# A change to a kernel

A Trainium2 kernel in raw Bass. Each change is traced through the code before it is run; then its result is given, and at the end why.

## The inputs

The reference program's inputs, by name, type and shape:

~~~text
x: float32 [64, 32, 512]
ctx_1024: float32 [64, 257, 512]
mask_Bx1x1xS2_fk0: float32 [64, 1, 1, 257]
L0_xattn_Wq: float32 [512, 512]
L0_xattn_bq: float32 [512]
L0_xattn_Wk: float32 [512, 512]
L0_xattn_bk: float32 [512]
L0_xattn_Wv: float32 [512, 512]
L0_xattn_bv: float32 [512]
L0_xattn_Wo: float32 [512, 512]
L0_xattn_bo: float32 [512]
L0_attn_in_proj_w: float32 [512, 2048]
L0_attn_conv_w: float32 [1024, 1, 4]
L0_attn_conv_b: float32 [1024]
L0_attn_x_proj_w: float32 [1024, 33]
L0_attn_dt_w: float32 [1024]
L0_attn_dt_b: float32 [1024]
L0_attn_A_log: float32 [1024, 16]
L0_attn_D: float32 [1024]
L0_attn_out_proj_w: float32 [1024, 512]
L0_ffn_w1: float32 [2048, 512]
L0_ffn_b1: float32 [2048]
L0_ffn_w2: float32 [512, 2048]
L0_ffn_b2: float32 [512]
~~~

## The kernel

This version passes the check below. Parts that the changes do not touch are left out, as marked.

~~~python
from contextlib import ExitStack
import concourse.bass as bass
import numpy as np
from concourse import mybir
P = 128
ALU = mybir.AluOpType
ACT = mybir.ActivationFunctionType
AX = mybir.AxisListType
F32 = mybir.dt.float32
BF16 = mybir.dt.bfloat16
B, S, D = 64, 32, 512
KEYS = 257
H, DEPTH = 16, 32
DI, NS, TAPS = 1024, 16, 4
FF = 2048
DC, IC, FC = D // P, DI // P, FF // P
# ... lines 17 to 27 left out
def wait(engine, semaphore, value):
    if isinstance(value, int) and value <= 0:
        return
    engine.wait_ge(semaphore, value)
def perceiver_kernel(nc, x, ctx_kv, mask, Wq, bq, Wk, bk, Wv, bv, Wo, bo, Win, conv_w, conv_b, Wx,
# ... lines 33 to 42 left out
    with ExitStack() as ctx:
        def sem(name):
            return ctx.enter_context(nc.semaphore(name))
        bank = [ctx.enter_context(nc.psum_tensor(f"bank{i}", [P, 512], F32)) for i in range(8)]
        def keep(name, shape, dt=F32):
            return ctx.enter_context(nc.sbuf_tensor(name, shape, dt))
        idf = keep("idf", [P, P])
# ... lines 50 to 62 left out
        win_sb = sb("win_sb", [P, DC, 2 * DI])
        wx_sb = sb("wx_sb", [P, IC, 2 * NS + 1])
        wout_sb = sb("wout_sb", [P, IC, D])
# ... lines 66 to 72 left out
        xn2T = sb("xn2T", [P, DC, P])
# ... lines 74 to 76 left out
        zs = sb("zs", [P, IC, P])
# ... lines 78 to 84 left out
        xD = sb("xD", [P, IC, P])
        stats = sb("stats", [P, 3, 12])
        ln_out = sb("ln_out", [P, D])
# ... lines 88 to 131 left out
        xblk = sd("xblk", [P, DC, TB])
        hq = sd("hq", [P, 2, FC, P], BF16)
# ... lines 134 to 139 stand in the diff
        w2q = h_sb[:, 0:2, :].rearrange("p a b -> p (a b)").bitcast(BF16).rearrange("p (j f) -> p j f", f=FF)
        tail = w1qT[:, :, :].rearrange("p a b -> p (a b)").bitcast(F32).rearrange("p (n d) -> p n d", d=D)
# ... lines 142 to 175 left out
        k_copied = sem("k_copied")
# ... lines 177 to 180 left out
        scored = sem("scored")
# ... lines 182 to 201 left out
        xn2T_copied = sem("xn2T_copied")
        in_psum = sem("in_psum")
        xpad_ready = sem("xpad_ready")
# ... lines 205 to 212 left out
        dtrow_psum = sem("dtrow_psum")
        dtrow_copied = sem("dtrow_copied")
# ... lines 215 to 219 left out
        scan_step = sem("scan_step")
# ... lines 221 to 228 left out
        tail_kept = sem("tail_kept")
        tail_gated = sem("tail_gated")
        y_ready = sem("y_ready")
        out_psum = sem("out_psum")
        x2_ready = sem("x2_ready")
# ... lines 234 to 269 left out
        CHAIN = [(0, 0), (0, 1), (0, 2)]
        for c in range(1, IC):
# ... lines 272 to 347 stand in the diff
                    part.out_rows(PREV)
# ... lines 349 to 356 stand in the diff
                    part.ffn_prefetch()
            part.gate(LAST, IC - 1)
            part.out_part(LAST, IC - 1)
# ... lines 360 to 366 left out
        def schedule(part, engine):
# ... lines 368 to 386 left out
            def interval(ta, tm, to, more):
                here, front, back = ta is not None, tm is not None, to is not None
                for b in range(BT):
                    following = here and (b < BT - 1 or more)
                    g = ta * BT + b if here else None
                    keys = DC * (g + 2) if following else 0
# ... lines 393 to 401 left out
                    if b == 0 and front:
                        part.x1_write(tm)
                        part.mamba_norm(tm)
# ... lines 405 to 407 left out
                    if here:
                        part.scores(g, ta, b, to)
                    if following:
                        part.kv_transpose(g + 1, ta + 2 if b == BT - 1 else 0)
                        if not isinstance(g, int) or g + 2 < B:
# ... lines 413 to 419 stand in the diff
                    if b == 2 and here and more:
                        part.ln_q_rstd(ta + 1)
                    if b == 3 and back:
                        part.out_rstd(to)
                    if b > 0:
                        place("a")
                    if here:
                        part.softmax(g)
# ... lines 428 to 434 stand in the diff
                        part.ln_q_rows(ta + 1)
                    if b == 3 and here and more:
                        part.q_product(ta + 1)
# ... lines 438 to 443 stand in the diff
                        part.keys_copy(g + 1, 0)
# ... lines 445 to 459 stand in the diff
                        part.mamba_in(tm, keys)
# ... lines 461 to 467 stand in the diff
                    place("b")
                    if b > 0 and here:
                        part.transpose_p(g)
                    if b == 0 and front:
# ... lines 472 to 509 stand in the diff
                        part.values_copy(g + 1, 1)
# ... lines 511 to 519 stand in the diff
                    if b == 3 and front:
                        part.mamba_keep(tm)
                    if b == 3 and back:
                        part.out_transpose(to, keys)
                    if b == 3 and here:
                        part.wo_product(ta, keys)
# ... lines 526 to 532 left out
        class Part:
# ... lines 534 to 555 left out
            def scores(self, g, t, b, to): pass
# ... lines 557 to 559 left out
            def weigh_values(self, g, t, b): pass
            def wo_product(self, t, keys): pass
# ... lines 562 to 567 stand in the diff
            def mamba_taps(self, t, q): pass
            def mamba_conv(self, t): pass
            def mamba_silu(self, t): pass
            def mamba_gate(self, t, keys): pass
            def gate_silu(self, t): pass
            def mamba_bcd(self, t, keys): pass
            def rows_load(self, t, i): pass
            def mamba_keep(self, t): pass
            def dt_row(self, t, keys): pass
# ... lines 577 to 580 left out
            def mamba_skip(self, t): pass
            def decays(self, t, halves): pass
            def scans(self, t, steps): pass
            def mamba_gated(self, t): pass
            def kept_sum(self, t): pass
# ... lines 586 to 591 stand in the diff
            def feed(self, t, c):
                self.multiply(t, c)
                self.scan(t, c)
# ... lines 595 to 598 left out
            def out_rows(self, t): pass
            def out_max(self, t): pass
# ... lines 601 to 606 stand in the diff
            return bank[2 + n % 3][:, 0:256].bitcast(BF16).rearrange("p (k q) -> p k q", k=4)
        def wT_out(n):
# ... lines 609 to 626 left out
        def apart(engine):
            engine.sem_inc(passed, 1)
        BQKV_DMAS, EARLY_DMAS, OTHER_DMAS = 9, 2, 9
        @block.sync
        def _(sp):
            sp.dma_start(idf[:], ident_f).then_inc(ident_loaded, 16)
            sp.dma_start(ln_out[0:B, :], ctx_kv[:, KEYS - 1, :]).then_inc(last_rows, 16)
            class Loads(Part):
# ... lines 635 to 660 left out
                def load_x(self, t):
# ... lines 662 to 664 left out
                    if isinstance(t, int) and t == 0:
# ... lines 666 to 668 left out
                def mamba_bcd(self, t, keys):
                    for i in range(2):
                        wait(sp, bc_loaded[i], 16 * t)
# ... lines 672 to 677 stand in the diff
                            sp.wait_ge(tail_fed, item(PREV, IC - 1))
                        else:
                            sp.wait_ge(tail_weighed, 2 * item(PREV, IC - 1) + 2)
                    elif not (isinstance(t, int) and t == 0):
                        sp.wait_ge(scan_step, 4 * IC * (t - 1) + DONE[IC - 1, 2 * i])
                    apart(sp)
                    sp.dma_start(BC[:, NS * i:NS * (i + 1), :], bcd_dram[NS * i:NS * (i + 1)].partition_broadcast(P)
                                 ).then_inc(bc_loaded[i], 16)
                def out_sum(self, t):
                    sp.wait_ge(x2_ready, t + 1)
                    apart(sp)
# ... lines 689 to 730 left out
            def rest_of_setup():
# ... lines 732 to 743 left out
                sp.dma_start(wout_sb[:], Wout.rearrange("(c p) n -> p c n", p=P)).then_inc(w_loaded, 16)
                sp.dma_start(win_sb[:], Win.rearrange("(c p) n -> p c n", p=P)).then_inc(w_loaded, 16)
# ... lines 746 to 766 left out
        def _(pe):
# ... lines 768 to 774 left out
            class Products(Part):
# ... lines 776 to 778 left out
                def kv_transpose(self, g, rows):
                    pe.wait_ge(ctx_loaded, 16 * (g + 1))
                    for i in range(2):
                        if i == 0:
                            wait(pe, v_copied, 2 * g - 1 if not isinstance(g, int) or g else 0)
                            wait(pe, xnT_copied, 1 if isinstance(g, int) and g == 1 else rows)
# ... lines 785 to 791 left out
                def last_values(self):
                    pe.wait_ge(scored, DC)
# ... lines 794 to 798 left out
                def kv_keys(self, g, b, ta, tm, to, more):
                    if isinstance(g, int) and g == 0:
                        pe.wait_ge(wk_grouped, DC)
                        pe.wait_ge(lastT_copied, 1)
                    wait(pe, k_copied, DC * g)
                    for j in range(2):
                        if b == 0 and j == 0 and to is not None:
# ... lines 806 to 818 stand in the diff
                        for m in (2 * j, 2 * j + 1):
# ... lines 820 to 826 left out
                def kv_values(self, g, h):
                    if isinstance(g, int) and g == 0:
# ... lines 829 to 834 left out
                def scores(self, g, t, b, to):
                    if b == 0:
                        pe.wait_ge(q_ready, t + 1)
                    pe.wait_ge(k_copied, DC * (g + 1))
                    if isinstance(g, int) and g == 0:
                        pe.wait_ge(kcol_ready, 1)
                    if isinstance(g, int) and g == 1:
                        pe.wait_ge(last_vT_ready, 1)
# ... lines 843 to 849 stand in the diff
                        for m in range(DC):
# ... lines 851 to 855 left out
                def transpose_p(self, g):
                    for h in range(2):
                        for m in range(DC):
                            pe.wait_ge(p_ready, DC * g + m + 1)
                            last = pe.transpose(bank[2 + h][:, m * P:(m + 1) * P], Pr[:, m, h * P:(h + 1) * P], idf[:])
# ... lines 861 to 876 left out
                def wo_product(self, t, keys):
                    pe.wait_ge(o_copied, HC * BT * (t + 1))
                    wait(pe, k_copied, keys)
# ... lines 880 to 882 left out
                def q_transpose(self, t):
                    pe.wait_ge(ln_done[0], t + 1)
                    pe.wait_ge(v_copied, 1 if isinstance(t, int) and t == 0 else 2 * BT * t - 1)
                    for c in range(DC):
                        last = pe.transpose(bank[0][:, c * P:(c + 1) * P], ln_out[:, c * P:(c + 1) * P], idf[:])
                    last.then_inc(xnT_psum, 1)
                def q_product(self, t):
                    if isinstance(t, int) and t == 0:
                        pe.wait_ge(k_copied, DC)
                        pe.wait_ge(wq_scaled, DC + 1)
                    if not (isinstance(t, int) and t < 2):
                        pe.wait_ge(zs_ready, 2 * (t - 1))
                    pe.wait_ge(xnT_copied, t + 1)
                    for m in range(DC):
                        for c in range(DC):
# ... lines 898 to 912 stand in the diff
                        for c in range(DC):
                            n = (4 * q + e) * P
                            last = pe.matmul(bank[6 + q % 2][:, e * P:(e + 1) * P], win_sb[:, c, n:n + P],
# ... lines 916 to 921 stand in the diff
                    wait(pe, x1_ready, t + 1)
                    self.in_product(1)
                def mamba_gate(self, t, keys):
                    wait(pe, k_copied, keys - DC // 2)
                    pe.wait_ge(bcd_copied, t + 1)
                    self.in_product(2)
                    wait(pe, k_copied, keys)
                    pe.wait_ge(xpad_ready, 2 * (t + 1))
                    pe.wait_ge(dtrow_copied, t + 1)
                    self.in_product(3)
                def mamba_bcd(self, t, keys):
                    pe.wait_ge(xs_ready, t + 1)
                    wait(pe, k_copied, keys)
                    pe.wait_ge(xpad_ready, 2 * (t + 1))
# ... lines 936 to 939 left out
                def dt_row(self, t, keys):
                    pe.wait_ge(bcd_copied, t + 1)
                    wait(pe, k_copied, keys - DC if not isinstance(keys, int) or keys else 0)
                    pe.matmul(bank[7][:, 0:P], idf[0:2 * NS + 1, 2 * NS:2 * NS + 1].broadcast_to([2 * NS + 1, P]), bcd[:],
                              start=True, stop=True).then_inc(dtrow_psum, 1)
                def mamba_out(self, t):
                    pe.wait_ge(y_ready, t + 1)
                    for c in range(IC):
                        last = pe.matmul(bank[5][:], zs[:, c, :], wout_sb[:, c, :], start=(c == 0), stop=(c == IC - 1))
                    last.then_inc(out_psum, 1)
                def weights_transpose(self, pieces):
                    for n in pieces:
# ... lines 952 to 956 left out
                        for k in range(4):
                            src = (w1q[:, n, k * P:(k + 1) * P] if n < FC
# ... lines 959 to 965 stand in the diff
                        if n % (NS // 2) == 0:
                            pe.wait_ge(tail_weighed, 2 * i + 1 + n // (NS // 2))
                        pe.matmul(bank[i % 2][:, 0:P], idf[:], state(i)[:, n, :], start=(n == 0), stop=False)
                    pe.wait_ge(xsD_ready, t + 1)
                    pe.matmul(bank[i % 2][:, 0:P], idf[:], xD[:, c, :], start=False, stop=True).then_inc(tail_summed, 1)
                def out_part(self, t, c):
# ... lines 972 to 978 stand in the diff
                    pe.wait_ge(ln_done[2], t + 1)
                    wait(pe, k_copied, keys)
                    pe.wait_ge(zs_ready, 2 * NT if isinstance(t, int) and t == NT - 1 else 2 * (t + 2))
                    for c in range(DC):
                        last = pe.transpose(bank[6][:, c * P:(c + 1) * P], ln_out[:, c * P:(c + 1) * P], idf[:])
# ... lines 984 to 1020 left out
        def _(act):
            act.wait_ge(setup_pool, 2)
            class Functions(Part):
                def weights_transpose(self, pieces):
                    act.wait_ge(x1_ready, NT)
                    for n in pieces:
                        act.wait_ge(wT_psum, n + 1)
                        act.copy(wT_out(n), wT_in(n)).then_inc(wT_copied, 1)
# ... lines 1029 to 1038 left out
                def group_keys(self):
                    act.wait_ge(wk_loaded, 16)
                    for c in range(DC):
                        act.copy(grouped(wk_sb, c), ungrouped(0, c)).then_inc(wk_grouped, 1)
                def keys_copy(self, g, j):
# ... lines 1044 to 1047 left out
                    for m in (2 * j, 2 * j + 1):
                        act.activation(KT[:, m, 0:KF], bank[6 + j][:, (m % 2) * KF:(m % 2 + 1) * KF],
                                       ACT.Identity, bias=bqkv[:, 1, m:m + 1]).then_inc(k_copied, 1)
                def values_copy(self, g, h):
                    wait(act, o_psum, g)
                    act.wait_ge(v_psum, 2 * g + h + 1)
                    act.copy(V[:, h, :], bank[h][:]).then_inc(v_copied, 1)
# ... lines 1055 to 1057 left out
                def q_transpose(self, t):
                    act.wait_ge(xnT_psum, t + 1)
                    wait(act, q_psum, t)
                    act.copy(xnT[:].rearrange("p c q -> p (c q)"), bank[0][:]).then_inc(xnT_copied, 1)
                def softmax(self, g):
                    for m in range(DC):
                        act.wait_ge(scored, DC * g + m + 1)
# ... lines 1065 to 1073 left out
                def mamba_rows(self, t):
                    if isinstance(t, int) and t == 0:
                        act.wait_ge(bias_stored, 16)
                    wait(act, xnT_psum, tiles(t + 2))
                    wait(act, xn3T_psum, t - 1)
                    self.layernorm_rows(1, t, x1[:])
# ... lines 1080 to 1095 left out
                def weigh_values(self, g, t, b):
# ... lines 1097 to 1099 left out
                    for j in range(HC):
                        rows = slice(j * DEPTH, (j + 1) * DEPTH)
                        act.copy(oT[rows, :, b * S:(b + 1) * S],
                                 bank[4][rows, :].rearrange("p (m q) -> p m q", m=DC)[:, :, j * S:(j + 1) * S]
                                 ).then_inc(o_copied, 1)
                def transpose_p(self, g):
                    act.wait_ge(pt_psum, 2 * g + 1)
                    act.copy(PT[:, 0].rearrange("p m q -> p (m q)"), bank[2][:]).then_inc(pt_copied, 1)
                    act.wait_ge(pt_psum, 2 * g + 2)
                    act.copy(PT[:, 1].rearrange("p m q -> p (m q)"), bank[3][:]).then_inc(pt1_copied, 1)
                def mamba_transpose(self, t, keys):
                    if isinstance(t, int) and t == 0:
# ... lines 1112 to 1118 stand in the diff
                    act.wait_ge(in_psum, 4 * t + q + 1)
                    act.copy(xpad[:, 16 * q:16 * (q + 1), TAPS - 1:],
                             bank[6 + q][:].rearrange("p (e s) -> p e s", s=S)).then_inc(xpad_ready, 1)
                def mamba_taps(self, t, q):
                    if q == 0:
                        if isinstance(t, int) and t == 0:
# ... lines 1125 to 1127 left out
                    act.wait_ge(xpad_ready, 2 * t + q + 1)
# ... lines 1129 to 1133 left out
                def mamba_silu(self, t):
                    act.wait_ge(conv_done, (TAPS - 1) * IC * (t + 1))
                    act.activation(xs[:], xs[:], ACT.Silu).then_inc(xs_ready, 1)
                    act.preload_act_table_set("natural_log_exp_and_others")
                def mamba_bcd(self, t, keys):
# ... lines 1139 to 1141 left out
                    act.copy(bcd[:], bank[6][0:2 * NS + 1, 0:P]).then_inc(bcd_copied, 1)
                def dt_row(self, t, keys):
                    act.wait_ge(dtrow_psum, t + 1)
# ... lines 1145 to 1154 stand in the diff
                    act.wait_ge(dt_step, 10 * t + 8)
                    act.activation(soft_tmp, dt[:], ACT.Abs).then_inc(dt_act, 1)
# ... lines 1157 to 1161 left out
                def mamba_skip(self, t):
                    wait(act, y_ready, t)
                    act.wait_ge(xs_ready, t + 1)
                    for c in range(IC):
                        last = act.mul(xD[:, c, :], xs[:, c, :], chan[:, 3, c:c + 1])
                    last.then_inc(xsD_ready, 1)
                def decays(self, t, halves):
                    first = isinstance(t, int) and t == 0
# ... lines 1170 to 1176 stand in the diff
                            elif not first:
                                act.wait_ge(scan_step, 4 * IC * (t - 1) + DONE[IC - 2 + c, 1])
                        for n in range(NS // 2 * half, NS // 2 * (half + 1)):
                            last = act.activation(
                                dA[:, c % 2, n * BT:(n + 1) * BT, 1:],
                                dt[:, c, :].rearrange("p (b s) -> p b s", s=S)[:, :, 1:],
                                ACT.Exp, scale=A_sb[:, c, n:n + 1])
                        if half == 1:
                            last.then_inc(dA_ready, 1)
                def out_transpose(self, t, keys):
                    act.wait_ge(xn3T_psum, t + 1)
                    if not (isinstance(t, int) and t == 0):
                        act.wait_ge(xn3_stored, 16 * t)
                    act.copy(xn3T[:].rearrange("p c q -> p (c q)"), bank[6][:]).then_inc(xn3T_copied, 1)
            schedule(Functions(), act)
            act.wait_ge(x2_ready, NT)
# ... lines 1193 to 1209 left out
            act.copy(brow, bank[5][:]).then_inc(rows_copied, 1)
            act.copy(srow, bank[4][:]).then_inc(rows_copied, 1)
# ... lines 1212 to 1215 left out
        def _(pool):
# ... lines 1217 to 1219 left out
            def rstd(i, t):
# ... lines 1221 to 1223 left out
                pool.tensor_scalar(stats[:, i, 8:9], stats[:, i, 7:8], LN_EPS, None, ALU.add).then_inc(ln_rstd[i], 1)
# ... lines 1225 to 1230 left out
            class Side(Part):
                def kv_keys(self, g, b, ta, tm, to, more):
                    wait(pool, scored, DC * g)
                    pool.wait_ge(mask_loaded, 16 * (g + 1))
                    apart(pool)
                    pool.tensor_scalar(maskn[:], maskb[:], -NEG, 1.0, ALU.mult, ALU.mult).then_inc(mask_scaled, 1)
                def ln_q_rstd(self, t):
                    rstd(0, t)
                def residual(self, t):
# ... lines 1240 to 1243 left out
                    else:
                        pool.wait_ge(bias_loaded, 16 * BT * (t + 1))
                        apart(pool)
                        pool.tensor_tensor(xbo[:], x_sb[:], bo_sb[:], ALU.add).then_inc(xbo_ready, 1)
                def mamba_norm(self, t):
                    rstd(1, t)
                def scans(self, t, steps):
                    for k in steps:
                        c, op = CHAIN[k]
                        if op == 2 and not whole(c):
                            pool.wait_ge(scan_step, 4 * IC * t + k + 1)
# ... lines 1255 to 1285 left out
        def _(dve):
# ... lines 1287 to 1303 left out
            class Elementwise(Part):
# ... lines 1305 to 1377 left out
                def x1_write(self, t):
# ... lines 1379 to 1387 left out
                    else:
                        dve.tensor_tensor(x1[:], bank[7][:], xbo[:], ALU.add).then_inc(x1_ready, 1)
                def bias_table(self):
                    dve.wait_ge(bias_psum, 1)
                    dve.wait_ge(early_loaded, 16 * EARLY_DMAS)
                    dve.tensor_tensor(bias_rows, bank[5][0:B, :], bo_sb[0:B, :], ALU.add).then_inc(bias_ready, 1)
# ... lines 1394 to 1399 left out
                def mamba_conv(self, t):
                    dve.wait_ge(xpad_zeroed, t + 1)
                    for half in range(2):
                        for k in range(1, TAPS):
                            for c in range(4 * half, 4 * half + 4):
                                acc = xs[:, c, :].rearrange("p (b s) -> p b s", s=S)
                                src = xpad[:, c * BT:(c + 1) * BT, TAPS - 1 - k:TAPS - 1 - k + S]
                                tap = convw[:, c, TAPS - 1 - k:TAPS - k]
                                if k == 1:
                                    dve.wait_ge(tap_done, IC * t + c + 1)
                                else:
                                    dve.wait_ge(conv_done, (TAPS - 1) * (IC * t + 4 * half) + 4 * (k - 2) + c % 4 + 1)
                                dve.scalar_tensor_tensor(acc, src, tap, acc, ALU.mult, ALU.add).then_inc(conv_done, 1)
                def mamba_steps(self, t):
                    dve.wait_ge(dtrow_copied, t + 1)
                    wait(dve, dA_ready, IC * t)
                    for c in range(IC):
                        dve.tensor_scalar(dt[:, c, :], BC[:, 2 * NS, :], chan[:, 1, c:c + 1], chan[:, 2, c:c + 1],
                                          ALU.mult, ALU.add).then_inc(dt_step, 1)
                def mamba_dt(self, t):
                    for i, half in enumerate((slice(0, IC // 2), slice(IC // 2, IC))):
                        dve.wait_ge(dt_act, 4 * t + 3 + i)
                        dve.scalar_tensor_tensor(dt[:, half, :], dt[:, half, :], 0.0, soft_tmp[:, half, :],
                                                 ALU.max, ALU.add).then_inc(dt_step, 1)
                def mamba_u(self, t):
                    if isinstance(t, int) and t == LAST:
                        dve.wait_ge(tail_kept, 2)
                        dve.wait_ge(tail_fed, item(PREV, IC - 1))
                    else:
                        wait(dve, y_ready, t)
                    for i, half in enumerate((slice(0, IC // 2), slice(IC // 2, IC))):
                        dve.wait_ge(dt_step, 10 * t + 9 + i)
                        dve.wait_ge(xs_ready, t + 1)
                        dve.tensor_tensor(u[:, half, :], dt[:, half, :], xs[:, half, :], ALU.mult).then_inc(u_ready, 1)
                def last_sum(self, t, c):
                    tile = hb[:, c % 2]
                    dve.wait_ge(scan_step, 4 * IC * t + DONE[c, 2])
                    if not whole(c):
                        dve.wait_ge(hb_added[c % 2], 16 * ((IC // 2 - c % 2) * t + c // 2 + 1))
                    n = NS // 2 if whole(c) else NS // 4
                    done = (2 * IC + 1) * t + 2 * c
                    while n > 1:
                        dve.tensor_tensor(tile[:, 0:n, :], tile[:, 0:n, :], tile[:, n:2 * n, :], ALU.add
                                          ).then_inc(sum_step, 1)
                        done += 1
                        dve.wait_ge(sum_step, done)
                        n //= 2
                    return dve.tensor_tensor(u[:, c, :], tile[:, 0, :], tile[:, 1, :], ALU.add)
                def scans(self, t, steps):
                    for k in steps:
# ... lines 1450 to 1452 left out
                        if op == 0:
# ... lines 1454 to 1458 left out
                            if c >= 2:
                                dve.wait_ge(scan_step, 4 * IC * t + DONE[c - 2, 3])
                            elif not (isinstance(t, int) and t == 0):
                                dve.wait_ge(scan_step, 4 * IC * (t - 1) + DONE[IC - 2 + c, 3])
                            ins = dve.tensor_tensor(tile, u[:, c, :].unsqueeze(1).broadcast_to([P, NS, P]),
                                                    BC[:, 0:NS, :], ALU.mult)
                        elif op == 1:
                            dve.wait_ge(scan_step, 4 * IC * t + DONE[c, 0])
                            dve.wait_ge(dA_ready, IC * t + c + 1)
                            ins = dve.tensor_tensor_scan(flat, dA[:, c % 2].rearrange("p n s -> p (n s)"), flat, 0.0,
                                                         ALU.mult, ALU.add)
                        elif op == 2:
                            dve.wait_ge(scan_step, 4 * IC * t + DONE[c, 1])
                            if c == 0:
                                dve.wait_ge(bc_loaded[1], 16 * (t + 1))
                            ins = dve.tensor_tensor(tile, tile, BC[:, NS:2 * NS, :], ALU.mult)
                        else:
# ... lines 1476 to 1489 stand in the diff
                def scan(self, t, c):
                    i = item(t, c)
                    flat = state(i).rearrange("p n q -> p (n q)")
                    dve.wait_ge(tail_fed, i)
                    dve.wait_ge(dA_ready, IC * t + c + 1)
                    dve.tensor_tensor_scan(flat, dA[:, c % 2].rearrange("p n s -> p (n s)"), flat, 0.0,
                                           ALU.mult, ALU.add).then_inc(tail_scanned, 1)
                def weigh(self, t, c):
                    i = item(t, c)
                    if i == 0:
                        dve.wait_ge(scan_step, 4 * IC * t + DONE[c, 1])
                    else:
                        dve.wait_ge(tail_scanned, i)
                    if c == 0:
                        dve.wait_ge(bc_loaded[1], 16 * (t + 1))
                    for n in range(2):
                        half = slice(NS // 2 * n, NS // 2 * (n + 1))
                        dve.tensor_tensor(state(i)[:, half, :], state(i)[:, half, :],
# ... lines 1508 to 1524 stand in the diff
                        dve.sem_inc(y_ready, 1)
                def mamba_gated(self, t):
                    dve.wait_ge(scan_step, 4 * IC * (t + 1))
                    dve.wait_ge(xsD_ready, t + 1)
                    dve.tensor_tensor(u[:], u[:], xD[:], ALU.add).then_inc(y_step, 1)
                    dve.wait_ge(y_step, t + 1)
                    dve.wait_ge(zs_ready, 2 * (t + 1))
                    dve.tensor_tensor(zs[:], u[:], zs[:], ALU.mult).then_inc(y_ready, 1)
                def out_sum(self, t):
                    dve.wait_ge(out_psum, t + 1)
# ... lines 1535 to 1537 left out
                    dve.tensor_tensor_reduce(x2[:], bank[5][:], x2[:], 1.0, LOWEST, ALU.add, ALU.max,
                                             stats[:, 2, 11:12]).then_inc(x2_ready, 1)
                def out_norm(self, t):
                    dve.wait_ge(x2_ready, t + 1)
# ... lines 1542 to 1566 left out
            dve.tensor_tensor(fs[:, 7, :], fs[:, 7, :], fs[:, 5, :], ALU.mult).then_inc(f_scaled, 1)
# ... lines 1568 to 1584 left out
            dve.tensor_scalar(s2_col, fs[:, 3, 0:DC], fg[:, 5:6], None, ALU.mult).then_inc(bias_cols, 1)
# ... lines 1586 to 1588 left out
            dve.tensor_tensor(b2_col, b2_col, r2_col, ALU.mult).then_inc(bias_cols, 1)
            dve.wait_ge(bias_cols, 3)
            dve.tensor_scalar(b2_col, b2_col, ROUND, ROUND, ALU.add, ALU.subtract).then_inc(bias_cols, 1)
            dve.wait_ge(bias_cols, 4)
            dve.tensor_tensor(b2_col, b2_col, s2_col, ALU.mult).then_inc(bias_cols, 1)
# ... lines 1594 to 1597 left out
            def result_rows(j, q, stored):
# ... lines 1599 to 1601 left out
                dve.tensor_tensor(orow[:, r, :], bank[q][:], srow, ALU.mult).then_inc(row_step, 1)
                dve.wait_ge(row_step, j + 1)
                dve.wait_ge(xb_ready, j + 1)
                dve.tensor_tensor(orow[:, r, :], orow[:, r, :], x2r[:, q, :], ALU.add).then_inc(o_ready, 1)
# ... lines 1606 to 1648 left out
~~~

## The check

Each version is built for the chip and then run in the instruction-level simulator with its race detector on. The run must end, and the outputs must be finite and agree with the reference within bounds. A version can fail by a data race, a semaphore race, a deadlock, NaN or inf, wrong values, a read of memory that it has not written, or a refusal by the build. The simulator fills memory that was never written with NaN and refuses most reads of bytes that still belong to an earlier tile.

## Change 1, to the kernel above

~~~diff
--- before.py
+++ after.py
@@ -134,6 +134,7 @@
         xq = sd("xq", [P, NT * P // TB, DC, TB], BF16)
         fmx = sd("fmx", [P, NT * FC // 4])
         third.close()
+        zs_last = win_sb[:, 0, 0:DI].rearrange("p (c q) -> p c q", q=P)
         def state(i):
             return hb[:, (i + 1) % 2]
         w1q = h_sb[:, 2:4, :].rearrange("p a b -> p (a b)").bitcast(BF16).rearrange("p (i d) -> p i d", d=D)
@@ -272,76 +273,73 @@
             CHAIN += [(c, 0), (c, 1), (c, 2), (c - 1, 3)]
         CHAIN.append((IC - 1, 3))
         DONE = {step: k + 1 for k, step in enumerate(CHAIN)}
-        FINISH = {(0, "a"): range(13, 14), (0, "b"): range(14, 16), (0, "c"): range(16, 20),
-                  (1, "a"): range(20, 21), (1, "b"): range(21, 24), (1, "c"): range(24, 26), (1, "d"): range(26, 28),
-                  (2, "a"): range(28, 29), (2, "t"): range(29, 31), (2, "p"): range(31, 32)}
-        BEGIN = {(2, "w"): range(0, 1), (2, "d"): range(1, 3), (2, "e"): range(3, 4), (3, "a"): range(4, 5),
-                 (3, "b"): range(5, 7), (3, "c"): range(7, 9), (3, "d"): range(9, 11), (3, "e"): range(11, 13)}
-        FINISH_DECAYS = {(0, "a"): ((4, 1),), (0, "t"): ((5, 0), (5, 1)), (0, "w"): ((6, 0),), (1, "m"): ((6, 1),),
-                         (1, "w"): ((7, 0),), (1, "d"): ((7, 1),)}
-        BEGIN_DECAYS = {(2, "b"): ((0, 0),), (2, "p"): ((0, 1),), (2, "c"): ((1, 0),), (2, "w"): ((1, 1),),
-                        (3, "m"): ((2, 0),), (3, "n"): ((2, 1),), (3, "p"): ((3, 0),), (3, "w"): ((3, 1), (4, 0))}
+        FINISH = {(0, "a"): range(21, 22), (0, "b"): range(22, 25), (0, "c"): range(25, 28),
+                  (1, "a"): range(28, 29), (1, "t"): range(29, 31), (1, "p"): range(31, 32)}
+        BEGIN = {(1, "w"): range(0, 1), (1, "d"): range(1, 3), (1, "e"): range(3, 4), (2, "a"): range(4, 5),
+                 (2, "b"): range(5, 7), (2, "c"): range(7, 9), (2, "d"): range(9, 11), (2, "e"): range(11, 12),
+                 (3, "a"): range(12, 13), (3, "b"): range(13, 15), (3, "c"): range(15, 17), (3, "d"): range(17, 19),
+                 (3, "e"): range(19, 21)}
+        FINISH_DECAYS = {(0, "n"): ((6, 1),), (0, "t"): ((7, 0), (7, 1))}
+        BEGIN_DECAYS = {(1, "b"): ((0, 0),), (1, "p"): ((0, 1),), (1, "c"): ((1, 0),), (1, "w"): ((1, 1),),
+                        (2, "m"): ((2, 0),), (2, "n"): ((2, 1),), (2, "p"): ((3, 0),), (2, "w"): ((3, 1),),
+                        (3, "m"): ((4, 0),), (3, "n"): ((4, 1),), (3, "p"): ((5, 0),), (3, "w"): ((5, 1), (6, 0))}
         LAST, PREV = NT - 1, NT - 2
         def item(t, c):
-            return c - 3 if t == PREV else c + 5
+            return c - 5 if t == PREV else c + 3
         def tail(part):
             part.x1_write(LAST)
             part.mamba_norm(LAST)
             part.weights_load()
             part.kept_sum(PREV)
-            part.weigh(PREV, 3)
-            part.decays(PREV, ((4, 1),))
+            part.decays(PREV, ((6, 1), (7, 0)))
             part.mamba_rows(LAST)
+            part.mamba_turn(LAST, 0)
             part.mamba_transpose(LAST, 0)
             part.mamba_in(LAST, 0)
-            part.feed(PREV, 4)
-            part.decays(PREV, ((5, 0), (5, 1)))
-            part.gate_kept(PREV)
-            part.gate(PREV, 3)
-            part.weigh(PREV, 4)
+            part.weigh(PREV, 5)
+            part.sum_states(PREV, 5)
+            part.decays(PREV, ((7, 1),))
+            part.feed(PREV, 6)
             part.mamba_pad(LAST, 0)
             part.mamba_taps(LAST, 0)
             part.mamba_pad(LAST, 1)
             part.mamba_taps(LAST, 1)
-            part.feed(PREV, 5)
+            part.weigh(PREV, 6)
             part.mamba_conv(LAST)
-            part.decays(PREV, ((6, 0), (6, 1)))
+            part.gate(PREV, 5)
             part.mamba_silu(LAST)
             part.mamba_bcd(LAST, 0)
             part.dt_row(LAST, 0)
-            part.gate(PREV, 4)
-            part.weigh(PREV, 5)
-            part.feed(PREV, 6)
-            part.decays(PREV, ((7, 0), (7, 1)))
-            part.gate(PREV, 5)
-            part.weigh(PREV, 6)
             part.multiply(PREV, 7)
+            part.sum_states(PREV, 6)
             part.rows_load(LAST, 0)
+            part.scan(PREV, 7)
             part.mamba_steps(LAST)
             part.mamba_softplus(LAST)
-            part.scan(PREV, 7)
             part.weigh(PREV, 7)
+            part.gate(PREV, 6)
             part.rows_load(LAST, 1)
             part.mamba_gate(LAST, 0)
+            part.gate_kept(PREV)
             part.mamba_dt(LAST)
             part.decays(LAST, ((0, 0), (0, 1)))
             part.mamba_u(LAST)
-            part.gate(PREV, 6)
-            part.multiply(LAST, 0)
+            part.sum_states(PREV, 7)
+            part.feed(LAST, 0)
+            part.decays(LAST, ((1, 0), (1, 1)))
+            part.gate_silu(LAST)
             part.gate(PREV, 7)
+            part.weigh(LAST, 0)
+            part.mamba_skip(LAST)
+            part.sum_states(LAST, 0)
             part.mamba_out(PREV)
-            part.scan(LAST, 0)
-            part.decays(LAST, ((1, 0), (1, 1)))
-            part.mamba_skip(LAST)
-            part.gate_silu(LAST)
-            part.weigh(LAST, 0)
             for c in range(1, IC):
                 part.feed(LAST, c)
                 if c + 1 < IC:
                     part.decays(LAST, ((c + 1, 0), (c + 1, 1)))
                 for n in range(6 * (c - 2), min(2 * FC, 6 * (c - 1)), 3) if c > 1 else ():
                     part.weights_transpose(range(n, min(2 * FC, n + 3)))
-                if c == 1:
+                if c == 2:
                     part.out_sum(PREV)
                     part.out_norm(PREV)
                     part.out_rstd(PREV)
@@ -349,8 +347,12 @@
                     part.out_max(PREV)
                 part.gate(LAST, c - 1)
                 part.weigh(LAST, c)
-                part.out_part(LAST, c - 1)
-                if c == 1:
+                part.sum_states(LAST, c)
+                if c == 2:
+                    part.out_part(LAST, 0)
+                if c > 1:
+                    part.out_part(LAST, c - 1)
+                if c == 2:
                     part.out_transpose(PREV, 0)
                     part.mamba_keep(LAST)
                 if c == IC - 1:
@@ -413,7 +415,7 @@
                             part.load_context(g + 2)
                     if b == 0 and here and more:
                         part.load_x(ta + 1)
-                    if b == 2 and front:
+                    if b == 1 and front:
                         part.dt_row(tm, keys)
                     if b == 1 and here and more:
                         part.ln_q(ta + 1)
@@ -428,7 +430,7 @@
                     if b == 0:
                         place("a")
                     place("m")
-                    if b == 2 and front:
+                    if b == 1 and front:
                         part.rows_load(tm, 0)
                         part.mamba_steps(tm)
                     if b == 2 and here and more:
@@ -438,6 +440,9 @@
                         part.q_spread(ta + 1)
                     if following:
                         part.kv_keys(g + 1, b, ta, tm, to, more)
+                    if b == 0 and front:
+                        part.mamba_rows(tm)
+                        part.mamba_turn(tm, keys)
                     if following and b == 0:
                         part.kv_values(g + 1, 0)
                     if following and b > 0:
@@ -445,15 +450,13 @@
                     if here:
                         part.normalise(g)
                     if b == 0 and front:
-                        part.mamba_rows(tm)
+                        part.mamba_transpose(tm, keys)
                     if following and b == 0:
                         part.keys_copy(g + 1, 0)
                     place("n")
                     if following:
                         part.keys_copy(g + 1, 1)
                     place("k")
-                    if b == 0 and front:
-                        part.mamba_transpose(tm, keys)
                     if b == 0 and here:
                         part.transpose_p(g)
                     if b == 0 and front:
@@ -461,7 +464,7 @@
                     place("t")
                     if b == 0 and front:
                         part.mamba_pad(tm, 0)
-                    if b == 2 and front:
+                    if b == 1 and front:
                         part.mamba_softplus(tm)
                         part.mamba_gate(tm, keys)
                         part.mamba_dt(tm)
@@ -472,38 +475,38 @@
                         part.mamba_taps(tm, 0)
                         part.mamba_pad(tm, 1)
                         part.mamba_taps(tm, 1)
-                    if b == 1 and front:
-                        part.mamba_silu(tm)
                     place("p")
                     if b == 3 and back:
                         part.out_rows(to)
                     if b == 3 and front:
                         part.mamba_skip(tm)
-                    if b == 2 and front:
+                    if b == 1 and front:
                         part.rows_load(tm, 1)
                     if following and b > 0:
                         part.kv_values(g + 1, 0)
                     if following:
                         part.values_copy(g + 1, 0)
+                    if b == 0 and front:
+                        part.mamba_conv(tm)
                     place("c")
                     if b == 3 and back:
                         part.out_max(to)
-                    if b == 0 and front:
-                        part.mamba_conv(tm)
-                    if b == 2 and back:
+                    if b == 1 and back:
                         part.mamba_gated(to)
-                    if b == 2 and front:
+                    if b == 1 and front:
                         part.mamba_u(tm)
                     if here:
                         part.weigh_values(g, ta, b)
                     if b == 0 and here and not front:
                         part.last_values()
+                    if b == 0 and front:
+                        part.mamba_silu(tm)
                     if b == 2 and here and not front:
                         part.bias_table()
                     place("w")
-                    if b == 2 and back:
+                    if b == 1 and back:
                         part.mamba_out(to)
-                    if b == 2 and front:
+                    if b == 1 and front:
                         part.gate_silu(tm)
                     if following:
                         part.kv_values(g + 1, 1)
@@ -511,9 +514,9 @@
                     if b == 2 and here and more:
                         part.q_transpose(ta + 1)
                     place("d")
-                    if b == 1 and front:
+                    if b == 0 and front:
                         part.mamba_bcd(tm, keys)
-                    if b == 2 and back:
+                    if b == 1 and back:
                         part.out_sum(to)
                         part.out_norm(to)
                     place("e")
@@ -562,6 +565,7 @@
             def x1_write(self, t): pass
             def mamba_norm(self, t): pass
             def mamba_rows(self, t): pass
+            def mamba_turn(self, t, keys): pass
             def mamba_transpose(self, t, keys): pass
             def mamba_in(self, t, keys): pass
             def mamba_pad(self, t, q): pass
@@ -586,6 +590,7 @@
             def multiply(self, t, c): pass
             def scan(self, t, c): pass
             def weigh(self, t, c): pass
+            def sum_states(self, t, c): pass
             def gate_kept(self, t): pass
             def gate(self, t, c): pass
             def out_part(self, t, c): pass
@@ -601,6 +606,8 @@
             def out_transpose(self, t, keys): pass
             def top_spread(self): pass
             def ffn_prefetch(self): pass
+        def gates(t):
+            return zs_last if t == LAST else zs[:]
         def tile_rows(t):
             return bass.ds(t * P, P)
         def wT_in(n):
@@ -672,6 +679,7 @@
                     sp.wait_ge(bcd_copied, t + 1)
                     sp.dma_start(bcd_dram, bcd[:]).then_inc(bcd_stored, 16)
                     sp.wait_ge(bcd_stored, 16 * (t + 1))
+                    apart(sp)
                 def rows_load(self, t, i):
                     if isinstance(t, int) and t == LAST:
                         if i == 0:
@@ -806,13 +814,11 @@
                             wait(pe, xn3T_copied, to)
                         if b == 0 and j == 1:
                             wait(pe, x1_ready, ta)
-                        if b == 1 and tm is not None:
-                            pe.wait_ge(xpad_ready, 2 * tm + j + 1)
-                        if b == 2 and j == 0 and tm is not None:
+                        if b == 1 and j == 0 and tm is not None:
                             pe.wait_ge(bcd_copied, tm + 1)
-                        if b == 2 and j == 1 and tm is not None:
+                        if b == 1 and j == 1 and tm is not None:
                             pe.wait_ge(dtrow_copied, tm + 1)
-                        if b == 3 and tm is not None:
+                        if b == 2 and tm is not None:
                             pe.wait_ge(zs_ready, 2 * tm + j + 1)
                         if b == 3 and j == 1 and more:
                             pe.wait_ge(q_ready, ta + 2)
@@ -843,7 +849,7 @@
                     if isinstance(g, int) and g == 3:
                         pe.wait_ge(bias_ready, 1)
                     wait(pe, o_copied, HC * g)
-                    if b == 3 and to is not None:
+                    if b == 2 and to is not None:
                         pe.wait_ge(x2_ready, to + 1)
                     apart(pe)
                     for j in range(HC):
@@ -898,15 +904,15 @@
                             last = pe.matmul(bank[7][:, m * P:(m + 1) * P], wq_sb[:, c, m * P:(m + 1) * P],
                                              xnT[:, c, :], start=(c == 0), stop=(c == DC - 1))
                     last.then_inc(q_psum, 1)
-                def mamba_transpose(self, t, keys):
+                def mamba_turn(self, t, keys):
                     if isinstance(t, int) and t == 0:
                         pe.wait_ge(w_loaded, 16 * OTHER_DMAS)
                     pe.wait_ge(ln_done[1], t + 1)
-                    wait(pe, k_copied, keys - DC // 2)
+                    wait(pe, scored, keys - DC)
                     if not (isinstance(t, int) and t < 2):
                         pe.wait_ge(xn3T_copied, t - 1)
                     for c in range(DC):
-                        last = pe.transpose(bank[6][:, c * P:(c + 1) * P], ln_out[:, c * P:(c + 1) * P], idf[:])
+                        last = pe.transpose(bank[5][:, c * P:(c + 1) * P], ln_out[:, c * P:(c + 1) * P], idf[:])
                     last.then_inc(xn2T_psum, 1)
                 def in_product(self, q):
                     for e in range(4):
@@ -916,6 +922,7 @@
                                              xn2T[:, c, :], start=(c == 0), stop=(c == DC - 1))
                     last.then_inc(in_psum, 1)
                 def mamba_in(self, t, keys):
+                    wait(pe, k_copied, keys - DC // 2)
                     pe.wait_ge(xn2T_copied, t + 1)
                     self.in_product(0)
                     wait(pe, k_copied, keys)
@@ -959,7 +966,7 @@
                                    else w2q[:, (n - FC) // 4, (4 * ((n - FC) % 4) + k) * P:(4 * ((n - FC) % 4) + k + 1) * P])
                             last = pe.transpose(bank[2 + n % 3][:, 64 * k:64 * (k + 1)].bitcast(BF16), src, idb[:])
                         last.then_inc(wT_psum, 1)
-                def weigh(self, t, c):
+                def sum_states(self, t, c):
                     i = item(t, c)
                     wait(pe, tail_gated, i - 1)
                     for n in range(NS):
@@ -972,7 +979,7 @@
                     if c == 0:
                         pe.wait_ge(x2_ready, t)
                     pe.wait_ge(tail_gated, item(t, c) + 1)
-                    last = pe.matmul(bank[5][:], zs[:, c, :], wout_sb[:, c, :], start=(c == 0), stop=(c == IC - 1))
+                    last = pe.matmul(bank[5][:], gates(t)[:, c, :], wout_sb[:, c, :], start=(c == 0), stop=(c == IC - 1))
                     if c == IC - 1:
                         last.then_inc(out_psum, 1)
                 def out_transpose(self, t, keys):
@@ -1112,7 +1119,7 @@
                         act.wait_ge(w_loaded, 16 * OTHER_DMAS)
                     act.wait_ge(xn2T_psum, t + 1)
                     wait(act, in_psum, 4 * t)
-                    act.copy(xn2T[:].rearrange("p c q -> p (c q)"), bank[6][:]).then_inc(xn2T_copied, 1)
+                    act.copy(xn2T[:].rearrange("p c q -> p (c q)"), bank[5][:]).then_inc(xn2T_copied, 1)
                 def mamba_pad(self, t, q):
                     if q == 0:
                         wait(act, dt_step, 10 * t)
@@ -1145,10 +1152,12 @@
                     wait(act, dt_step, 10 * t)
                     act.copy(BC[:, 2 * NS, :], bank[7][:, 0:P]).then_inc(dtrow_copied, 1)
                 def gate_silu(self, t):
-                    wait(act, out_psum, t)
+                    if not (isinstance(t, int) and t == LAST):
+                        wait(act, out_psum, t)
+                    tile = zs_last if isinstance(t, int) and t == LAST else zs[:]
                     for i in range(2):
                         act.wait_ge(in_psum, 4 * t + i + 3)
-                        act.activation(zs[:, 4 * i:4 * (i + 1), :].rearrange("p e q -> p (e q)"), bank[6 + i][:],
+                        act.activation(tile[:, 4 * i:4 * (i + 1), :].rearrange("p e q -> p (e q)"), bank[6 + i][:],
                                        ACT.Silu).then_inc(zs_ready, 1)
                     act.preload_act_table_set("natural_log_exp_and_others")
                 def mamba_softplus(self, t):
@@ -1170,7 +1179,7 @@
                     for c, half in halves:
                         if half == 0:
                             act.wait_ge(dt_step, 10 * t + (9 if c < IC // 2 else 10))
-                            if isinstance(t, int) and (t == LAST or t == PREV and c >= 6):
+                            if isinstance(t, int) and t == LAST:
                                 act.wait_ge(tail_scanned, item(t, c) - 2)
                             elif c >= 2:
                                 act.wait_ge(scan_step, 4 * IC * t + DONE[c - 2, 1])
@@ -1476,14 +1485,14 @@
                             ins = self.last_sum(t, c)
                         ins.then_inc(scan_step, 1)
                 def kept_sum(self, t):
-                    self.last_sum(t, 2).then_inc(scan_step, 1)
+                    self.last_sum(t, 4).then_inc(scan_step, 1)
                 def multiply(self, t, c):
                     i = item(t, c)
                     if c == 0:
                         dve.wait_ge(u_ready, 2 * (t + 1))
                         dve.wait_ge(bc_loaded[0], 16 * (t + 1))
                     if i == 1:
-                        dve.wait_ge(scan_step, 4 * IC * t + DONE[3, 1] + 1)
+                        dve.wait_ge(scan_step, 4 * IC * t + DONE[5, 1] + 1)
                     wait(dve, tail_summed, i - 1)
                     dve.tensor_tensor(state(i), u[:, c, :].unsqueeze(1).broadcast_to([P, NS, P]), BC[:, 0:NS, :],
                                       ALU.mult).then_inc(tail_fed, 1)
@@ -1508,17 +1517,17 @@
                                           BC[:, NS + NS // 2 * n:NS + NS // 2 * (n + 1), :], ALU.mult
                                           ).then_inc(tail_weighed, 1)
                 def gate_kept(self, t):
-                    dve.wait_ge(scan_step, 4 * IC * t + DONE[3, 1] + 1)
+                    dve.wait_ge(scan_step, 4 * IC * t + DONE[5, 1] + 1)
                     dve.wait_ge(xsD_ready, t + 1)
-                    dve.tensor_tensor(u[:, 0:3, :], u[:, 0:3, :], xD[:, 0:3, :], ALU.add).then_inc(tail_kept, 1)
+                    dve.tensor_tensor(u[:, 0:5, :], u[:, 0:5, :], xD[:, 0:5, :], ALU.add).then_inc(tail_kept, 1)
                     dve.wait_ge(tail_kept, 1)
                     dve.wait_ge(zs_ready, 2 * (t + 1))
-                    dve.tensor_tensor(zs[:, 0:3, :], u[:, 0:3, :], zs[:, 0:3, :], ALU.mult).then_inc(tail_kept, 1)
+                    dve.tensor_tensor(zs[:, 0:5, :], u[:, 0:5, :], zs[:, 0:5, :], ALU.mult).then_inc(tail_kept, 1)
                 def gate(self, t, c):
                     i = item(t, c)
                     dve.wait_ge(tail_summed, i + 1)
                     dve.wait_ge(zs_ready, 2 * (t + 1))
-                    dve.tensor_tensor(zs[:, c, :], bank[i % 2][:, 0:P], zs[:, c, :], ALU.mult).then_inc(tail_gated, 1)
+                    dve.tensor_tensor(gates(t)[:, c, :], bank[i % 2][:, 0:P], gates(t)[:, c, :], ALU.mult).then_inc(tail_gated, 1)
                     if t == PREV and c == IC - 1:
                         dve.wait_ge(tail_kept, 2)
                         dve.wait_ge(tail_gated, i + 1)
~~~

### Trace

1. The hunks in order.
- `zs_last`: a view of `win_sb[:, 0, 0:DI]`.
- FINISH, BEGIN and the decay tables move; `item` becomes `c - 5` / `c + 3`; the tail is reordered.
- The loop's `out_sum(PREV)` group moves to c == 2, and `out_part(LAST, 0)` moves there.
- `interval`: `dt_row`, steps, gate, u, gated and out move from b == 2 to 1; silu and bcd move from b == 1 to 0; `mamba_turn` is split off.
- `gates(t)` is added, and `apart(sp)` is added in bcd.
- PE waits: `kv_keys` and `scores` shift by one b.
- `mamba_turn` writes bank 5, and ACT copies from bank 5.
- PE `weigh` becomes `sum_states`; `out_part` and `gate` use `gates(t)`.
- `gate_silu` has a LAST branch, and the decays wait is narrowed.
- `kept_sum` takes chunk 4, and `gate_kept` covers 0:5.

2. Do the scan tables cover the chain? Indices: 0; 1-2; 3; 4; 5-6; 7-8; 9-10; 11; 12; 13-14; 15-16; 17-18; 19-20, then 21; 22-24; 25-27; 28; 29-30; 31. All 32 appear once. In CHAIN, (c,0) is at 4c-1 for c > 0: (5,1) is 20, (6,1) is 24, (7,0) is 27, (7,1) is 28, (6,3) is 30.

3. Are decays early enough, and not circular?
- Decay (2,0) at (2,m) waits DONE[0,1] = 2, run at (1,d).
- (3,0) at (2,p) waits DONE[1,1] = 5, run at (2,a).
- (4,0) at (3,m) waits 9, run at (2,c).
- (5,0) at (3,p) waits 13, run at (3,a).
- (6,0) at (3,w) waits 17, run at (3,c).
- (7,0) at (0,t) waits 21, run at (3,e).
- The consumers (6,1) at (0,b) and (7,1) at (1,a) come after the halves at (0,n) and (0,t).
- For the next tile, (1,0) at (1,c) waits previous DONE[7,1] = 29, run at (1,a).

No cycle in these.

4. The front moved to b == 1. `mamba_steps` overwrites dt after `wait(dve, dA_ready, IC * t)`, and the last decays of t-1 sit at (0,t). `rows_load(tm, 0)` waits DONE[7,0] = 28, run at (0,c); `rows_load(tm, 1)` waits DONE[7,2] = 30, run at (1,t). `mamba_gated(to)` follows (1,p), where index 31 runs, and `mamba_u` waits `y_ready >= t`. Then `gate_silu` waits `out_psum >= t`, so zs is rewritten only after `mamba_out(to)`.

5. Banks 6 and 7. At b == 0 `mamba_in` writes bank 6; its new line `wait(pe, k_copied, keys - DC // 2)` covers the keys read from it, and bank 7 keeps `wait(pe, k_copied, keys)`. The removed `xpad_ready` waits at b == 1: `mamba_bcd` on PE already waits `xpad_ready, 2 * (t + 1)` and now precedes `kv_keys` of b == 1. That call waits `bcd_copied` for j = 0 and `dtrow_copied` for j = 1. At b == 2 the `zs_ready` waits follow the gate products of b == 1. Closed.

6. Is bank 5 free for `mamba_turn`? The `x2_ready` wait in `scores` suggests that scores use bank 5; those lines are left out. `wait(pe, scored, keys - DC)` asks for DC*(g+1). Who increments `scored` is left out too. If ACT reads scores from PSUM, is it finished? `ln_done[1]` comes from ACT's `mamba_rows`, after `softmax(g)`, and the Trainium skill (PSUM page) calls ScalarE's queue strict FIFO. Queue order alone is not a completion guarantee, but the increment of `ln_done[1]`, which PE waits for, sits on a later ACT compute instruction and covers such an ACT reader; the accumulated chain through the DVE reads and `scored` covers a DVE reader there.
The next writer in bank 5 is `mamba_out(to)` or `scores(g+1)`, both behind PE's `pe.wait_ge(xn2T_copied, t + 1)`. In the tail, keys = 0 drops the wait, but `ln_done[1]` for LAST needs x1, which needs `wo_product`, which needs all `o_copied`; those follow the last scores.

7. Can ACT and PE block each other at b == 0? PE runs `kv_keys`, then `mamba_turn`, which needs `mamba_rows`; ACT issues that after softmax and before the keys copies. ACT's copy of xn2T needs the turn. Keys copies follow, then `mamba_in`. DVE's conv needs taps, which ACT issues earlier; silu comes after, and `mamba_bcd` after that. No loop.
`mamba_out(to)` fills bank 5 at b == 1, so the first score set to meet it is b == 2, where `x2_ready` is now waited.

8. Tail counts. Items: PREV 5, 6, 7 are 0, 1, 2; LAST c is c + 3, up to 10. `state(0)` is hb slot 1, matching chunk 5. The interval stops at 21 counted steps; `kept_sum` makes 22, and `multiply` with i == 1 waits `DONE[5, 1] + 1` = 22. `scan(6)` needs tail_fed 1, given by that multiply. Multiply 7 needs tail_summed 1 (item 0, slot 1). LAST 0 needs tail_summed 2 (item 1, slot 0). `sum_states` of item i waits tail_gated i-1, the gate of item i-2 in the same bank: item 3 needs 2, reached by gate(PREV, 6), and item 5 needs 4, reached by gate(LAST, 0) at c == 1.

9. Is the dropped `t == PREV and c >= 6` case needed? Decay (7,0) of PREV now waits DONE[5,1] = 21, the last dA slot 1 reader, already counted. (6,0) was in the interval. LAST 0 waits `tail_scanned >= 1`, the scan of chunk 6; LAST 1 waits 2, chunk 7. Closed.

10. Tail waits between engines. DVE: kept, weigh 5, feed 6, weigh 6, conv, gate 5, multiply 7, scan 7, steps, weigh 7, gate 6, gate_kept, dt, u. PE: turn, in, sum 5, bcd, dt_row, sum 6, gate product, sum 7. Gate 5 needs sum 5, which needs only weigh 5 and the older xsD. Steps need dt_row, which needs silu, which needs conv, earlier. Sum 7 needs gate 5. `mamba_u` needs `tail_kept >= 2`, now before it, and `tail_fed >= 2`. SP's second load waits tail_weighed 6, from weigh 7.

11. xD rewritten by `mamba_skip(LAST)`: is `sum_states(PREV, 7)` finished? `wait(act, y_ready, t)` is met by the increment in gate(PREV, 7), after tail_summed 3. `sum_states(LAST, 0)` then waits `xsD_ready`. `gate_kept` covers 0:5, and `last_sum(t, 4)` fills u[:, 4]. Zs chunks 5, 6, 7 are gated singly: 8 in all, before `mamba_out(PREV)`.

12. `zs_last` bytes. `in_product(q)` reads columns `(4 * q + e) * P`: q 0 and 1 read 0..1023, q 2 and 3 read 1024..2047. `gate_silu(LAST)` writes 0..1023 of chunk 0 after in_psum 4t+3, issued and completed after q 0 and 1 of the last tile. The view is 8 by 128 of what the unchanged float matmul operand holds, so the operands are legal SBUF. `gates(t)` is used only with Python integers. Dropping `out_psum` there is sound because zs itself is not written.
Do the later `sd` buffers overlay these bytes while the tail still reads them? Their placement is left out; no printed line shows an overlap.

13. Bank 5 between PREV and LAST: `out_part(LAST, 0)` waits `x2_ready >= LAST`, and `out_sum(PREV)` runs at c == 2 before gate(LAST, 1) and weigh(LAST, 2). PE's sum for c == 2 needs weigh(LAST, 2), which DVE reaches after out_sum; that needs `mamba_out(PREV)`, issued earlier on PE. `out_transpose(PREV)` waits `zs_ready` 2*NT, already given. No cycle.

14. The added `apart(sp)` only increments `passed`. No printed line waits on that semaphore.

15. Every count and buffer traced closes. The riskiest new access is `gate_silu(LAST)` writing into `win_sb`, closed by `act.wait_ge(in_psum, 4 * t + i + 3)`; next is the turn into bank 5, closed by `scored` with `ln_done[1]`. What remains is the unseen placement of the feed-forward buffers. The forecast is a pass.

Verdict before the run: it passes the check (chance of passing: 77 in 100).

### Result

The version passed the check. It also gave the right result on a Trainium2 chip.

## Why change 1 passed

A near version failed with a data race:

~~~text
PsumBankConflict: PSUM bank conflict (core 0): PE WRITE(bank7) and the earlier Activation READ(bank7) both use PSUM bank 7, partitions 0-31, and nothing orders them: the earlier instruction is Activation instruction #166 and engine PE is only synchronized with Activation instructions through #165.
Prior Instruction I-4243 : ACT TensorCopy wait:S[dtrow_psum]>=1 out=[dt.float32@BC_set+4096:[[4224, 128], [1, 128]]] in=[dt.float32@bank7_set:[[512, 128], [1, 128]]]  update:S[dtrow_copied]++1
[cut]
~~~

From that version to this one:

~~~diff
--- before.py
+++ after.py
@@ -815,11 +815,9 @@
                         if b == 0 and j == 1:
                             wait(pe, x1_ready, ta)
-                        if b == 1 and tm is not None:
-                            pe.wait_ge(xpad_ready, 2 * tm + j + 1)
-                        if b == 2 and j == 0 and tm is not None:
+                        if b == 1 and j == 0 and tm is not None:
                             pe.wait_ge(bcd_copied, tm + 1)
-                        if b == 2 and j == 1 and tm is not None:
+                        if b == 1 and j == 1 and tm is not None:
                             pe.wait_ge(dtrow_copied, tm + 1)
-                        if b == 3 and tm is not None:
+                        if b == 2 and tm is not None:
                             pe.wait_ge(zs_ready, 2 * tm + j + 1)
                         if b == 3 and j == 1 and more:
@@ -852,5 +850,5 @@
                         pe.wait_ge(bias_ready, 1)
                     wait(pe, o_copied, HC * g)
-                    if b == 3 and to is not None:
+                    if b == 2 and to is not None:
                         pe.wait_ge(x2_ready, to + 1)
                     apart(pe)
@@ -911,5 +909,5 @@
                         pe.wait_ge(w_loaded, 16 * OTHER_DMAS)
                     pe.wait_ge(ln_done[1], t + 1)
-                    wait(pe, x2_ready, t - 1)
+                    wait(pe, scored, keys - DC)
                     if not (isinstance(t, int) and t < 2):
                         pe.wait_ge(xn3T_copied, t - 1)
~~~

The riskiest place is PSUM bank 7 at b == 1. The change moves `part.dt_row(tm, keys)` and `part.mamba_steps(tm)` from b == 2 to b == 1, so the PE product of `dt_row` fills `bank[7][:, 0:P]` and ACT reads it in `act.copy(BC[:, 2 * NS, :], bank[7][:, 0:P]).then_inc(dtrow_copied, 1)` during b == 1. The next PE writer of bank 7 is the second key group, j == 1, of `kv_keys` in that same b. The line that keeps it right is `if b == 1 and j == 1 and tm is not None:` with `pe.wait_ge(dtrow_copied, tm + 1)`.

The near version kept that wait at b == 2, and at b == 1 `kv_keys` waited only on `k_copied`, `ctxT_copied` and `xpad_ready`, which all count earlier ACT copies. The repair also changes the `x2_ready` wait in `scores` and the wait in `mamba_turn`; the message does not concern those. Its message names this ACT copy, I-4243 with `dtrow_copied` as its update, as the earlier read of bank 7, and says PE is synchronized only through #165, one short of #166. The PE write's own instruction is cut; it is likely the j == 1 key product. The rule comes from the message: a PE write and an ACT read of one bank and the same partitions need an order. The PSUM page agrees, by bank and quadrant.

The trace in hindsight. The forecast was right. Step 5 decided it: it names the `bcd_copied` and `dtrow_copied` waits that now stand at b == 1, the second being the protection the near version lacked. Step 15 ranked other accesses as riskiest, the write into `win_sb` and the turn into bank 5.

Step 6 rested on left-out lines for who increments `scored` and who uses bank 5, and its "accumulated chain" was not shown in printed lines. Step 12 left the placement of the `sd` buffers open. The pass settles both doubts for the simulator; the chip run gave the right result, which is no proof of order.

To carry over. When a stage that passes data through a shared PSUM bank moves to another trip of an unrolled schedule, check that the bank's next writer in that trip is still ordered after the last reader, here by the wait on `dtrow_copied`.
